# A change to a kernel

A Trainium2 kernel in Tile. Each change is traced through the code before it is run; then its result is given, and at the end why.

## The inputs

From the reference program:

~~~python
kernel_name = 'mk_conv_attn_hybrid_d2_conv_nchw128_f0d9c6'
~~~

The reference program's inputs, by name, type and shape:

~~~text
x: float32 [4, 128, 64, 64]
L0_conv_Wq: float32 [64, 128]
L0_conv_sq: float32 [64]
L0_conv_bq: float32 [64]
L0_conv_Wk: float32 [64, 128]
L0_conv_sk: float32 [64]
L0_conv_bk: float32 [64]
L0_conv_Wvg: float32 [256, 128]
L0_conv_svg: float32 [256]
L0_conv_bvg: float32 [256]
L0_conv_Wp: float32 [128, 128]
L0_conv_sp: float32 [128]
L0_conv_bp: float32 [128]
L1_attn_W: float32 [128, 128]
L1_attn_b: float32 [128]
L1_ffn_W: float32 [128, 128]
L1_ffn_V: float32 [128, 128]
L1_ffn_gamma: float32 [128]
L1_ffn_beta: float32 [128]
~~~

## The kernel

This version passes the check below. Parts that the changes do not touch are left out, as marked.

~~~python
# ... lines 1 to 5 stand in the diff
from concourse.masks import make_identity
from concourse._compat import with_exitstack
F32 = mybir.dt.float32
I32 = mybir.dt.int32
AF = mybir.ActivationFunctionType
ALU = mybir.AluOpType
AX = mybir.AxisListType
PSUM = bass.MemoryType.PSUM
DRAM = bass.MemoryType.DRAM
P = 128
B, C, N = 4, 128, 4096
DQ = 64
SCALE = DQ ** -0.5
GROUP = 4
NT = N // P
EPS_GN, EPS_LN, EPS_BN = 1e-5, 1e-5, 1e-5
QB = 512
NB = N // QB
NQ = QB // P
PAIRS = NT // 2
LAG = 2
SHIFT = 48.0
L, W = 32, 12
G = N // L
GB = QB // L
DEN_LO, DEN_HI = 2.0**-60, 2.0**100
TOL = 2.0**-18
SQ, BQ, SK, BK, SG, BG, GAMMA, BETA = range(8)
@with_exitstack
def conv_attn_hybrid_kernel(
    ctx: ExitStack,
    tc: tile.TileContext,
    x: bass.AP,
    wts: bass.AP,
    cols: bass.AP,
    rows: bass.AP,
    out: bass.AP,
):
# ... lines 44 to 49 stand in the diff
    wx_d = dram.tile([B, C, N], F32, name="wx_d")
    w = const.tile([P, 8 * P], F32, name="w")
    nc.sync.dma_start(w, wts)
    w_q, w_k, w_v, w_g, w_p, w_a, w_f, v_t = (w[:, bass.ts(i, P)] for i in range(8))
    par = const.tile([P, 8], F32, name="par")
    nc.sync.dma_start(par, cols)
    bpc = const.tile([P, 1], F32, name="bpc")
    nc.sync.dma_start(bpc, rows[3:4, :].rearrange("a p -> p a"))
    bc = const.tile([P, 4, P], F32, name="bc")
    for i in range(4):
        nc.sync.dma_start(bc[:, i, :], rows[i, :].partition_broadcast(P))
    def col(i):
        return par[:, i : i + 1]
    ident = const.tile([P, P], F32, name="ident")
    make_identity(nc, ident)
    gavg = const.tile([P, P], F32, name="gavg")
    nc.gpsimd.memset(gavg, 1.0 / GROUP)
    gview = gavg.rearrange("p (g c) -> p g c", c=GROUP)
# ... lines 68 to 71 left out
    nc.gpsimd.affine_select(
        out=gview, in_=gview, compare_op=ALU.is_ge, fill=0.0, base=GROUP - 1,
        pattern=[[GROUP, P // GROUP], [0, GROUP]], channel_multiplier=-1,
    )
    mhalf = const.tile([P, NQ], F32, name="mhalf")
    nc.gpsimd.memset(mhalf, -0.5)
    ones = const.tile([P, 1], F32, name="ones")
# ... lines 79 to 97 stand in the diff
        bad = const.tile([1, 1], I32, name="bad")
        n_ok = ps.tile([1, 1], F32, tag="f", name="n_ok")
        nc.tensor.matmul(n_ok, lhsT=par_ok[:, 0:1], rhs=ones, start=True, stop=True)
        nc.vector.tensor_scalar(bad, n_ok, P - 0.5, None, ALU.is_lt)
    again = nc.values_load(bad[0:1, 0:1], min_val=0, max_val=1, skip_runtime_bounds_check_because="a comparison gives 0 or 1")
    with tc.If(again > 0):
        general(
            tc, x, out, t2_d, wx_d,
            (w_q, w_k, w_vs, w_g, w_ps, w_a, w_f, v_t),
# ... lines 107 to 136 stand in the diff
                nonlocal o
                n, p, e, acc = fifo.popleft()
                if p == 0:
                    o = None
                o = weigh(o, n, p, e)
                if p == PAIRS - 1:
                    finish(n, o, acc)
# ... lines 144 to 158 stand in the diff
                        acc = accp.tile([P, 2, QB], F32, tag="acc", name="acc", bufs=2)
                        nc.vector.tensor_tensor(acc, first, e, ALU.add)
                    else:
                        nc.vector.tensor_tensor(acc, acc, e, ALU.add)
                    fifo.append((n, p, e, acc))
                    if len(fifo) > LAG:
# ... lines 165 to 171 stand in the diff
        def denominators(acc, at, rinv):
            nc.vector.tensor_tensor(acc[:, 0, :], acc[:, 0, :], acc[:, 1, :], ALU.add)
            m = ps_m.tile([P, NQ], F32, tag="m", name="md")
            for j in range(NQ):
                nc.tensor.matmul(
                    m[:, j : j + 1], lhsT=acc[:, 0, bass.ts(j, P)], rhs=ones,
                    start=True, stop=True,
# ... lines 179 to 182 left out
        def move(blocks, dst):
            nonlocal n_moves
            d = work.tile([P, 4, NQ, 32], F32, tag="d", name="d", bufs=2)
            nc.vector.transpose(d.rearrange("q a j i -> q j a i"), blocks)
            via = turn_d[n_moves % len(turn_d)]
# ... lines 188 to 192 left out
        def layernorm(src, dst):
            mv = stat.tile([P, NQ, 2], F32, tag="mv", name="mv")
            rstd = stat.tile([P, NQ], F32, tag="rstd", name="rstd")
            for j in range(NQ):
                s6 = stat.tile([P, 6], F32, tag="s6", name="s6")
                nc.vector.bn_stats(s6, src[j])
                nc.vector.bn_aggr(mv[:, j, :], s6)
            inv_sqrt(rstd, mv[:, :, 1], EPS_LN)
            for j in range(NQ):
                nc.vector.tensor_scalar(
                    dst[j], src[j], mv[:, j, 0:1], rstd[:, j : j + 1],
                    ALU.subtract, ALU.mult,
                )
        def tiles(t):
# ... lines 207 to 280 stand in the diff
                r = bass.ts(half, DQ)
                return k[r, bass.ts(p, P)], q[r, bass.ts(n, QB)]
            def weigh(o, n, p, e):
                if o is None:
                    o = [ps_o.tile([P, QB], F32, tag="o", name=f"o{r}") for r in range(2)]
                for h in range(2):
                    for r in range(2):
# ... lines 288 to 293 left out
            def finish(n, o, acc):
                cs, ts = bass.ts(n, QB), bass.ts(n, NQ)
                og = work.tile([P, QB], F32, tag="og", name="og")
                nc.scalar.copy(og, o[1])
                nc.vector.tensor_tensor(og, o[0], og, ALU.add)
                nc.vector.tensor_tensor(og, og, gate[:, cs], ALU.mult)
                rinv = stat.tile([P, NQ], F32, tag="rinv", name="rinv")
                xb = work.tile([P, QB], F32, tag="xb", name="xb")
                t = work.tile([P, 4, NQ, 32], F32, tag="t", name="t", bufs=2)
                yt = work.tile([P, 4, NQ, 32], F32, tag="h2", name="yt")
                ht = work.tile([P, 4, NQ, 32], F32, tag="th", name="ht")
                nc.sync.dma_start(xb, x[b, :, cs])
                nc.gpsimd.tensor_scalar(xb, xb, bpc, None, ALU.add)
                def sums():
                    denominators(acc, b * NT + n * NQ, rinv)
                    move(xb.rearrange("c (j f k) -> c j f k", j=NQ, f=4), t)
                def projection():
                    m = ps_m.tile([P, QB], F32, tag="m", name="mt")
                    nc.tensor.matmul(m, lhsT=wt["ps"], rhs=og, start=True, stop=True)
                    move(m.rearrange("c (j f k) -> c j f k", j=NQ, f=4), yt)
                def tokens():
                    for j in range(NQ):
                        nc.vector.scalar_tensor_tensor(
                            t[:, :, j, :], yt[:, :, j, :], rinv[:, j : j + 1], t[:, :, j, :],
                            ALU.mult, ALU.add,
                        )
                    nc.sync.dma_start(t_d[b, n], t)
                    layernorm(tiles(t), quarters(h[:, ts, :]))
                    move(h[:, ts, :].rearrange("q j (p i) -> q j p i", p=4), ht)
                def queries():
                    m = ps_m.tile([P, QB], F32, tag="m", name="mq")
                    nc.tensor.matmul(
# ... lines 326 to 344 stand in the diff
                    nc.tensor.matmul(
                        o, lhsT=h[:, NQ * a + 2 * i + half, :], rhs=e[:, half, :],
                        start=(a == n and i == 0 and half == 0),
# ... lines 348 to 354 stand in the diff
                for j in range(NQ):
                    nc.tensor.matmul(
                        ot, lhsT=h[:, NQ * n + j, :],
                        rhs=t[:, :, j, :, :].rearrange("q p k j -> q k p j"),
                        start=(j == 0), stop=(j == NQ - 1),
                    )
                nc.vector.tensor_reduce(
# ... lines 362 to 379 stand in the diff
                rinv = stat.tile([P, NQ], F32, tag="rinv", name="rinv")
                t = work.tile([P, 4, NQ, 32], F32, tag="t", name="t1", bufs=2)
                h2 = work.tile([P, NQ, C], F32, tag="h2", name="h2")
                th = work.tile([P, QB], F32, tag="th", name="th")
                t1 = work.tile([P, NQ, C], F32, tag="og", name="t1b")
                nc.sync.dma_start(t, t_d[b, n])
                def tokens():
                    at = (B + b) * NT + n * NQ
                    den = den_all[:, at : at + NQ]
                    nc.vector.tensor_reduce(den, slots[:, bass.ts(n, NQ), :], AX.X, ALU.add)
                    nc.vector.reciprocal(rinv, den)
                    m = ps_m.tile([P, NQ, P], F32, tag="m", name="mt")
                    for j in range(NQ):
                        nc.tensor.transpose(m[:, j, :], oacc[:, n, bass.ts(j, P)], ident)
                    for j in range(NQ):
                        nc.vector.scalar_tensor_tensor(
                            t1[:, j, :].rearrange("q (p i) -> q p i", p=4),
                            m[:, j, :].rearrange("q (p i) -> q p i", p=4), rinv[:, j : j + 1],
                            t[:, :, j, :], ALU.mult, ALU.add,
                        )
                    layernorm(quarters(t1), quarters(h2))
                def result():
                    m = ps_m.tile([P, QB], F32, tag="m", name="mr")
                    for j in range(NQ):
                        nc.tensor.transpose(m[:, bass.ts(j, P)], t1[:, j, :], ident)
                    t2 = work.tile([P, QB], F32, tag="xb", name="t2")
                    nc.scalar.copy(t2, m)
                    nc.sync.dma_start(t2_d[b, :, cs], t2)
                def turn():
                    m = ps_m.tile([P, QB], F32, tag="m", name="mh")
                    for j in range(NQ):
                        nc.tensor.transpose(m[:, bass.ts(j, P)], h2[:, j, :], ident)
                    nc.scalar.copy(th, m)
                def inputs():
# ... lines 414 to 431 stand in the diff
                        e = ep.tile([P, 2, QB], F32, tag="e", name="e")
                        for half in range(2):
                            at = NQ * a + 2 * i + half
                            nc.tensor.matmul(
                                ps[:, half, :], lhsT=qt[:, bass.ts(at, P)],
                                rhs=qt[:, bass.ts(n, QB)], start=True, stop=True,
                            )
                        for half in range(2):
                            at = NQ * a + 2 * i + half
                            nc.scalar.activation(
                                e[:, half, :], ps[:, half, :], AF.Exp, bias=shift,
                                accum_out=slots[:, at, n : n + 1],
# ... lines 444 to 449 left out
                        if o is None:
                            o = ps_o.tile([P, QB], F32, tag="o", name="o")
                        fifo.append((n, a, i, e, o))
                        clock += 1
                        if len(fifo) > LAG:
                            direct()
                            if a == n and i == 0:
# ... lines 457 to 464 stand in the diff
                                nc.sync.dma_start(
                                    t[bass.ts(f, 32), p], d[bass.ts(p, 32), f]
                                )
# ... lines 468 to 484 stand in the diff
    with ExitStack() as st:
        scan = st.enter_context(tc.tile_pool(name="scan", bufs=1))
        ps_r = st.enter_context(tc.tile_pool(name="ps_r", bufs=1, space=PSUM))
        t2 = scan.tile([P, B, N], F32, name="t2s")
        for b in range(B):
            nc.sync.dma_start(t2[:, b, :], t2_d[b])
        y = scan.tile([P, L // 2, B, G, 2], F32, name="y")
        state = scan.tile([P, B, G + 1], F32, name="state")
        nc.gpsimd.memset(state[:, :, 0:1], 0.0)
        HB = B // 2
        banks = [[ps_r.tile([P, 512], F32, tag=f"r{s}{i}", name="ps_r") for i in range(3)] for s in range(2)]
        for s in range(2):
            for i in range(3):
                nc.tensor.matmul(
                    banks[s][i][:, : HB * G], lhsT=ident, rhs=wxs[:, 0, :HB, :, 0],
                    start=True, stop=True, skip_group_check=True,
                )
        mv = scan.tile([P, 2], F32, name="bn_mv")
        nc.vector.bn_aggr(mv, bn_st.rearrange("p a b -> p (a b)"))
        gain = scan.tile([P, 1], F32, name="gain")
        inv_sqrt(gain, mv[:, 1:2], EPS_BN)
        nc.vector.tensor_mul(gain, gain, col(GAMMA))
        bias = scan.tile([P, 1], F32, name="bias")
        nc.vector.tensor_mul(bias, mv[:, 0:1], gain)
        nc.vector.tensor_sub(bias, col(BETA), bias)
        halves = [slice(s * HB, (s + 1) * HB) for s in range(2)]
        steps = list(range(L - W, L)) + list(range(L))
        def bank(k, s):
            return banks[s][k % 3][:, : HB * G].rearrange("p (b g) -> p b g", g=G)
        def at(tile_, i, bs):
            return tile_[:, i // 2, bs, :, i % 2]
        def preload(k):
            if k < len(steps):
                for s, bs in enumerate(halves):
                    nc.vector.tensor_scalar(bank(k, s), at(wxs, steps[k], bs), gain, None, ALU.mult)
        todo: deque = deque()
        preload(1)
        preload(2)
        for k, i in enumerate(steps):
            for s, bs in enumerate(halves):
                dst = state[:, bs, 1:] if k == W - 1 else at(y, i, bs)
                if k == 0:
                    nc.scalar.activation(dst, at(wxs, i, bs), AF.Sigmoid, bias=bias, scale=gain)
                    continue
                before = state[:, bs, :G] if k == W else at(y, i - 1, bs)
                nc.tensor.matmul(
                    bank(k, s), lhsT=wt["vt"], rhs=before, start=False, stop=True,
                    skip_group_check=True,
                )
                nc.scalar.activation(dst, bank(k, s), AF.Sigmoid, bias=bias)
            if k > 0:
                preload(k + 2)
            if k >= W:
                todo.extend((i - 3, b) for b in range(B) if i % 4 == 3)
                for j in range(len(todo) if i == L - 1 else min(1, len(todo))):
                    i0, b = todo.popleft()
                    to = t2[:, b, :].rearrange("p (g i s) -> p g i s", i=L // 2, s=2)
                    to = to[:, :, i0 // 2 : i0 // 2 + 2, :]
                    nc.vector.tensor_tensor(
                        to, to, y[:, i0 // 2 : i0 // 2 + 2, b, :, :].rearrange("p i g s -> p g i s"),
                        ALU.add,
                    )
                    if i0 == L - 4:
                        nc.sync.dma_start(out[b], t2[:, b, :])
        gap = scan.tile([P, B, G - 1], F32, name="gap")
        nc.vector.tensor_sub(gap, state[:, :, 1:G], at(y, L - 1, slice(0, B))[:, :, : G - 1])
        nc.vector.tensor_mul(gap, gap, gap)
        nc.vector.tensor_scalar(gap, gap, TOL * TOL, None, ALU.is_le)
        nc.vector.tensor_reduce(par_ok[:, 2:3], gap, AX.XY, ALU.min)
        nc.vector.tensor_mul(par_ok[:, 0:1], par_ok[:, 1:2], par_ok[:, 2:3])
    keep_ctx.close()
def general(tc, x, out, t2_d, wx_d, weights, col, par, bc, ident, gavg, inv_sqrt):
    nc = tc.nc
    w_q, w_k, w_vs, w_g, w_ps, w_a, w_f, v_t = weights
    QB = 256
    NQ = QB // P
    NB = N // QB
    KC = 1024
    NC = N // KC
    CS = 256
    LS = 128
    ctx = ExitStack()
    keep = ctx.enter_context(tc.tile_pool(name="gkeep", bufs=1))
    bn_st = keep.tile([P, B * NB, 6], F32, name="gbn_st")
    with ExitStack() as st:
        big = st.enter_context(tc.tile_pool(name="g_big", bufs=1))
        pp = st.enter_context(tc.tile_pool(name="g_pp", bufs=14))
        ptp = st.enter_context(tc.tile_pool(name="g_ptp", bufs=3))
        work = st.enter_context(tc.tile_pool(name="g_work", bufs=2))
        stat = st.enter_context(tc.tile_pool(name="g_stat", bufs=8))
        ps_s = st.enter_context(tc.tile_pool(name="g_ps_s", bufs=2, space=PSUM))
        ps_t = st.enter_context(tc.tile_pool(name="g_ps_t", bufs=2, space=PSUM))
        ps_o = st.enter_context(tc.tile_pool(name="g_ps_o", bufs=1, space=PSUM))
        ps_m = st.enter_context(tc.tile_pool(name="g_ps_m", bufs=1, space=PSUM))
        pending: deque = deque()
        def pop():
            if pending:
                pending.popleft()()
        def flush():
            while pending:
                pop()
        def attention(score_mm, scale, v, key_tile, finish):
            def scores(n, s):
                mx = stat.tile([P, NC], F32, tag="mx", name="mx")
                ls = stat.tile([P, NC], F32, tag="ls", name="ls")
                chunks = []
                for c in range(NC):
                    ps = ps_s.tile([P, 2, 512], F32, tag="s", name="ps")
                    for half in range(2):
                        lhsT, rhs = score_mm(n * NQ + s, c, half)
                        nc.tensor.matmul(ps[:, half, :], lhsT=lhsT, rhs=rhs, start=True, stop=True)
                    p = pp.tile([P, KC], F32, tag="p", name="p")
                    nc.vector.tensor_scalar(
                        p, ps.rearrange("p a b -> p (a b)"), scale, None, ALU.mult, ALU.max,
                        accum_out=mx[:, c : c + 1],
                    )
                    chunks.append(p)
                    pop()
                nmax = stat.tile([P, 1], F32, tag="nmax", name="nmax")
                nc.vector.tensor_reduce(nmax, mx, AX.X, ALU.max, negate=True)
                for c in range(NC):
                    nc.scalar.activation(
                        chunks[c], chunks[c], AF.Exp, bias=nmax, accum_out=ls[:, c : c + 1]
                    )
                rinv = stat.tile([P, 1], F32, tag="rinv", name="rinv")
                nc.vector.tensor_reduce(rinv, ls, AX.X, ALU.add)
                nc.vector.reciprocal(rinv, rinv)
                return chunks, rinv
            def weigh(o, probs, s, alone):
                pairs = [(c, j) for c in (2 * s, 2 * s + 1) for j in range(0, KC // P, 2)]
                ready: deque = deque()
                def products():
                    c, j, pt = ready.popleft()
# ... lines 618 to 623 left out
                for m, (c, j) in enumerate(pairs):
                    tp = ps_t.tile([P, 2, QB], F32, tag="t", name="tp")
                    for i in range(2):
                        for q in range(NQ):
                            nc.tensor.transpose(
                                tp[:, i, bass.ts(q, P)], probs[q][c][:, bass.ts(j + i, P)], ident
# ... lines 630 to 635 left out
                    ready.append((c, j, pt))
# ... lines 637 to 655 left out
        def layernorm(src, dst):
            mv = stat.tile([P, NQ, 2], F32, tag="mv", name="mv")
            rstd = stat.tile([P, NQ], F32, tag="rstd", name="rstd")
            for j in range(NQ):
                s6 = stat.tile([P, 6], F32, tag="s6", name="s6")
# ... lines 661 to 668 left out
        def group_norm(b):
            xb = big.tile([P, N], F32, tag="x", name="xb")
            for i in range(2):
                nc.sync.dma_start(xb[:, bass.ts(i, N // 2)], x[b, :, bass.ts(i, N // 2)])
            xg = big.tile([P, N], F32, tag="xg", name="xg")
            mv = stat.tile([P, 2], F32, tag="gmv", name="gmv")
            dev = stat.tile([P, 3], F32, tag="gdev", name="gdev")
            def stats():
                s6 = stat.tile([P, 8, 6], F32, tag="gs6", name="gs6", bufs=1)
                for i in range(8):
                    nc.vector.bn_stats(s6[:, i, :], xb[:, bass.ts(i, 512)])
                nc.vector.bn_aggr(mv, s6.rearrange("p a b -> p (a b)"))
            def mean():
                m = ps_m.tile([P, 1], F32, tag="m", name="gm")
                nc.tensor.matmul(m, lhsT=gavg, rhs=mv[:, 0:1], start=True, stop=True)
                nc.vector.tensor_copy(dev[:, 0:1], m)
                nc.vector.tensor_sub(dev[:, 1:2], mv[:, 0:1], dev[:, 0:1])
                nc.vector.scalar_tensor_tensor(
                    dev[:, 1:2], dev[:, 1:2], dev[:, 1:2], mv[:, 1:2], ALU.mult, ALU.add
                )
            def normalise():
                m = ps_m.tile([P, 1], F32, tag="m", name="gv")
                nc.tensor.matmul(m, lhsT=gavg, rhs=dev[:, 1:2], start=True, stop=True)
                nc.vector.tensor_copy(dev[:, 2:3], m)
                inv_sqrt(dev[:, 2:3], dev[:, 2:3], EPS_GN)
                nc.vector.tensor_scalar(
                    xg, xb, dev[:, 0:1], dev[:, 2:3], ALU.subtract, ALU.mult
                )
            return xb, xg, [stats, mean, normalise]
        def project(xg):
            q = big.tile([P, N], F32, tag="q", name="q")
            k = big.tile([P, N // 2], F32, tag="k", name="k")
            v = big.tile([P, NT, P], F32, tag="v", name="v")
            for ch in range(N // 512):
                cs = bass.ts(ch, 512)
                ps = ps_s.tile([P, 2, 512], F32, tag="s", name="pqk")
                nc.tensor.matmul(ps[:, 0, :], lhsT=w_q, rhs=xg[:, cs], start=True, stop=True)
                nc.tensor.matmul(ps[:, 1, :], lhsT=w_k, rhs=xg[:, cs], start=True, stop=True)
                nc.vector.tensor_scalar(
                    q[:, cs], ps[:, 0, :], col(SQ), col(BQ), ALU.mult, ALU.add
                )
                h = slice(0, DQ) if ch < 4 else slice(DQ, P)
                nc.vector.tensor_scalar(
                    k[h, bass.ts(ch % 4, 512)], ps[h, 1, :], par[h, SK : SK + 1],
                    par[h, BK : BK + 1], ALU.mult, ALU.add,
                )
                pv = ps_s.tile([P, 2, 512], F32, tag="s", name="pvg")
                for i in range(4):
                    nc.tensor.matmul(
                        pv[:, 0, bass.ts(i, P)], lhsT=xg[:, bass.ts(4 * ch + i, P)], rhs=w_vs,
                        start=True, stop=True,
                    )
                nc.tensor.matmul(pv[:, 1, :], lhsT=w_g, rhs=xg[:, cs], start=True, stop=True)
                vc = v[:, bass.ts(ch, 4), :]
                nc.vector.tensor_tensor(
                    vc, pv[:, 0, :].rearrange("p (i c) -> p i c", c=P),
                    bc[:, 1:2, :].to_broadcast([P, 4, P]), ALU.add,
                )
                nc.scalar.activation(vc, vc, AF.Sigmoid)
                nc.scalar.activation(
                    xg[:, cs], pv[:, 1, :], AF.Sigmoid, bias=col(BG), scale=col(SG)
                )
                pop()
            return q, k, v
        def layer0(xb, gate, q, k, v):
            t = big.tile([P, NT, C], F32, tag="t", name="t")
            h = big.tile([P, NT, C], F32, tag="h", name="h")
            qt = big.tile([P, N], F32, tag="qt", name="qt")
            def score_mm(i, c, half):
# ... lines 738 to 741 left out
            def finish(n, o, rinv):
                cs, ts = bass.ts(n, QB), bass.ts(n, NQ)
                og = work.tile([P, QB], F32, tag="og", name="og")
                nc.vector.tensor_tensor(og, o, gate[:, cs], ALU.mult)
                def tokens():
                    m = ps_m.tile([P, 2 * NQ, P], F32, tag="m", name="mt")
                    for j in range(NQ):
                        nc.tensor.transpose(m[:, j, :], xb[:, bass.ts(n * NQ + j, P)], ident)
                    for j in range(NQ):
                        nc.tensor.matmul(
                            m[:, NQ + j, :], lhsT=og[:, bass.ts(j, P)], rhs=w_ps,
                            start=True, stop=True,
                        )
                    nc.vector.tensor_tensor(
                        t[:, ts, :], m[:, :NQ, :], bc[:, 3:4, :].to_broadcast([P, NQ, P]), ALU.add
                    )
                    for j in range(NQ):
                        tj = t[:, n * NQ + j, :]
                        nc.vector.scalar_tensor_tensor(
                            tj, m[:, NQ + j, :], rinv[j], tj, ALU.mult, ALU.add
                        )
                    layernorm(t[:, ts, :], h[:, ts, :])
                ht = work.tile([P, QB], F32, tag="ht", name="ht")
                def turn():
                    m = ps_m.tile([P, QB], F32, tag="m", name="mh")
                    for j in range(NQ):
                        nc.tensor.transpose(m[:, bass.ts(j, P)], h[:, n * NQ + j, :], ident)
                    nc.scalar.copy(ht, m)
                def queries():
                    m = ps_m.tile([P, QB], F32, tag="m", name="mq")
                    nc.tensor.matmul(m, lhsT=w_a, rhs=ht, start=True, stop=True)
                    nc.vector.tensor_copy(qt[:, cs], m)
                pending.extend([tokens, turn, queries])
            attention(score_mm, SCALE, v, key_tile, finish)
            return t, h, qt
        def layer1(b, t, h, qt):
            def score_mm(i, c, half):
# ... lines 779 to 781 left out
            def finish(n, o, rinv):
                cs, ts = bass.ts(n, QB), bass.ts(n, NQ)
                og = work.tile([P, QB], F32, tag="og", name="oa")
                nc.vector.tensor_copy(og, o)
                h2 = work.tile([P, NQ, C], F32, tag="h2", name="h2")
                th = work.tile([P, 2, QB], F32, tag="th", name="th")
                def tokens():
                    m = ps_m.tile([P, NQ, P], F32, tag="m", name="mt")
                    for j in range(NQ):
                        nc.tensor.transpose(m[:, j, :], og[:, bass.ts(j, P)], ident)
                    for j in range(NQ):
                        tj = t[:, n * NQ + j, :]
                        nc.vector.scalar_tensor_tensor(
                            tj, m[:, j, :], rinv[j], tj, ALU.mult, ALU.add
                        )
                    layernorm(t[:, ts, :], h2)
                def turn():
                    m = ps_m.tile([P, 2, QB], F32, tag="m", name="mh")
                    for j in range(NQ):
                        nc.tensor.transpose(m[:, 0, bass.ts(j, P)], t[:, n * NQ + j, :], ident)
                        nc.tensor.transpose(m[:, 1, bass.ts(j, P)], h2[:, j, :], ident)
                    nc.scalar.copy(th, m)
                    nc.sync.dma_start(t2_d[b, :, cs], th[:, 0, :])
                def inputs():
                    m = ps_m.tile([P, QB], F32, tag="m", name="mw")
                    nc.tensor.matmul(m, lhsT=w_f, rhs=th[:, 1, :], start=True, stop=True)
                    wx = work.tile([P, QB], F32, tag="wx", name="wx")
                    nc.vector.tensor_copy(wx, m)
                    nc.vector.bn_stats(bn_st[:, b * NB + n, :], wx)
                    nc.sync.dma_start(wx_d[b, :, cs], wx)
                pending.extend([tokens, turn, inputs])
            attention(score_mm, 1.0, h, key_tile, finish)
        xb, xg, steps = group_norm(0)
        pending.extend(steps)
        flush()
        for b in range(B):
            q, k, v = project(xg)
            flush()
            t, h, qt = layer0(xb, xg, q, k, v)
            if b + 1 < B:
                xb, xg, steps = group_norm(b + 1)
# ... lines 823 to 825 left out
    scan = ctx.enter_context(tc.tile_pool(name="g_scan", bufs=2))
    ps_r = ctx.enter_context(tc.tile_pool(name="g_ps_r", bufs=2, space=PSUM))
    mv = keep.tile([P, 2], F32, name="gbn_mv")
# ... lines 829 to 833 left out
    for ck in range(N // CS):
        cs = bass.ts(ck, CS)
        wx = scan.tile([P, B, CS], F32, tag="wx", name="wxc")
# ... lines 837 to 845 left out
        for part in range(CS // LS):
            ps = ps_r.tile([P, LS, B], F32, tag="r", name="ps_r")
            nc.tensor.matmul(
                ps, lhsT=ident, rhs=wn[:, bass.ts(part, LS), :], start=True, stop=False,
# ... lines 850 to 862 left out
def kernel(**inputs):
# ... lines 864 to 891 left out
    for name, a in given.items():
        a = _np.ascontiguousarray(a)
        arrays[f"in_{name}_dram"] = a
        args.append(nc.dram_tensor(f"in_{name}_dram", a.shape, _mybir.dt.from_np(a.dtype), kind="ExternalInput").ap())
    args.append(nc.dram_tensor("out_0_dram", (B, C, N), F32, kind="ExternalOutput").ap())
# ... lines 897 to 900 left out
~~~

## The check

Each version is built for the chip and then run in the instruction-level simulator with its race detector on. The run must end, and the outputs must be finite and agree with the reference within bounds. A version can fail by a data race, a semaphore race, a deadlock, NaN or inf, wrong values, a read of memory that it has not written, or a refusal by the build. The simulator fills memory that was never written with NaN and refuses most reads of bytes that still belong to an earlier tile. Tile gives a tile its slot at its first write; tiles of one tag take their slots in the order in which the code first writes them, while other ready work may be reordered; a deadlock over slots is found when the kernel is built. The race detector takes semaphore waits and drains, with what follows from them, as order. Queue order serves between TensorE's matmuls and transposes, except in the row-tile case below; on another engine it does not order a compute instruction's write after an earlier compute instruction's read, whatever the distance. It also counts as data races, when nothing orders them, two engines on one PSUM bank and 32-partition quadrant, reads included; two matmuls from different row tiles of one tiling mode into one bank and quadrant; and two Pool instructions in which different Q7 cores both read or both write the same 16 partitions, the cores being counted from each operand's start partition. A wait on an engine's compute instruction covers its earlier compute instructions. Most reads of SBUF or PSUM bytes last written under another tensor's name are refused, padding included.

## Change 1, to the kernel above

~~~diff
--- before.py
+++ after.py
@@ -1,5 +1,6 @@
 from collections import deque
 from contextlib import ExitStack
+from functools import partial
 import concourse.bass as bass
 import concourse.tile as tile
 from concourse import mybir
@@ -44,6 +45,7 @@
     nc = tc.nc
     const = ctx.enter_context(tc.tile_pool(name="const", bufs=1))
     dram = ctx.enter_context(tc.tile_pool(name="dram", bufs=1, space=DRAM))
+    wxs_d = dram.tile([B, P, L // 2, G, 2], F32, name="wxs_d")
     t_d = dram.tile([B, NB, P, 4, NQ, 32], F32, name="t_d")
     turn_d = [dram.tile([P, 4, NQ, 32], F32, name=f"turn{i}_d") for i in range(8)]
     t2_d = dram.tile([B, C, N], F32, name="t2_d")
@@ -79,19 +81,20 @@
     nc.gpsimd.memset(ones, 1.0)
     shift = const.tile([P, 1], F32, name="shift")
     nc.gpsimd.memset(shift, -SHIFT)
-    w_vs = const.tile([P, P], F32, name="w_vs")
-    nc.vector.tensor_mul(w_vs, w_v, bc[:, 0, :])
-    w_ps = const.tile([P, P], F32, name="w_ps")
-    nc.vector.tensor_mul(w_ps, w_p, bc[:, 2, :])
+    nc.vector.tensor_mul(w_v, w_v, bc[:, 0, :])
+    nc.vector.tensor_mul(w_p, w_p, bc[:, 2, :])
+    w_vs, w_ps = w_v, w_p
+    par2 = const.tile([P, 2], F32, name="par2")
+    nc.vector.tensor_scalar(par2, par[:, SG : BG + 1], 0.5, None, ALU.mult)
     def inv_sqrt(dst, var, eps):
         n = dst.shape[1]
         nc.gpsimd.tensor_scalar(dst, var, eps, None, ALU.add)
         nc.gpsimd.tensor_tensor(dst, dst, mhalf[:, :n], ALU.pow)
     par_ok = const.tile([P, 4], F32, name="par_ok")
     fast(
-        tc, x, out, t_d, t2_d, turn_d,
+        tc, x, out, t_d, t2_d, wxs_d, turn_d,
         dict(qk=w[:, DQ : DQ + P], vs=w_vs, g=w_g, ps=w_ps, a=w_a, f=w_f, vt=v_t),
-        col, par, bpc, bc, ident, gavg, ones, shift, inv_sqrt, par_ok,
+        col, par, par2, bpc, bc, ident, gavg, ones, shift, inv_sqrt, par_ok,
     )
     with ExitStack() as st:
         ps = st.enter_context(tc.tile_pool(name="ps_f", bufs=1, space=PSUM))
@@ -107,30 +110,32 @@
             col, par, bc, ident, gavg, inv_sqrt,
         )
 def fast(
-    tc, x, out, t_d, t2_d, turn_d, wt, col, par, bpc, bc, ident, gavg, ones, shift, inv_sqrt, par_ok
+    tc, x, out, t_d, t2_d, wxs_d, turn_d, wt, col, par, par2, bpc, bc, ident, gavg, ones,
+    shift, inv_sqrt, par_ok,
 ):
     nc = tc.nc
     keep_ctx = ExitStack()
     keep = keep_ctx.enter_context(tc.tile_pool(name="keep", bufs=1))
-    wxs = keep.tile([P, L // 2, B, G, 2], F32, name="wxs")
     bn_st = keep.tile([P, B * NB, 6], F32, name="bn_st")
     den_all = keep.tile([P, 2 * B * NT], F32, name="den_all")
     with ExitStack() as st:
         big = st.enter_context(tc.tile_pool(name="big", bufs=1))
-        ep = st.enter_context(tc.tile_pool(name="ep", bufs=5))
+        ep = st.enter_context(tc.tile_pool(name="ep", bufs=4))
         accp = st.enter_context(tc.tile_pool(name="accp", bufs=1))
         work = st.enter_context(tc.tile_pool(name="work", bufs=1))
         stat = st.enter_context(tc.tile_pool(name="stat", bufs=4))
         ps_s = st.enter_context(tc.tile_pool(name="ps_s", bufs=2, space=PSUM))
         ps_o = st.enter_context(tc.tile_pool(name="ps_o", bufs=3, space=PSUM))
         ps_m = st.enter_context(tc.tile_pool(name="ps_m", bufs=1, space=PSUM))
+        ahead: deque = deque()
         pending: deque = deque()
         def nothing():
             pass
-        def flush():
-            while pending:
+        done = set()
+        def flush(until=None):
+            while pending and until not in done:
                 pending.popleft()()
-        def attention(score_mm, bias, scale, weigh, finish):
+        def attention(score_mm, bias, scale, weigh, finish, need):
             fifo: deque = deque()
             o = None
             def pop():
@@ -144,15 +149,13 @@
             for n in range(NB):
                 acc = first = None
                 for p in range(PAIRS):
+                    need(n, p)
                     ps = ps_s.tile([P, 2, QB], F32, tag="s", name="ps")
                     for h in range(2):
                         lhsT, rhs = score_mm(n, p, h)
                         nc.tensor.matmul(ps[:, h, :], lhsT=lhsT, rhs=rhs, start=True, stop=True)
                     e = ep.tile([P, 2, QB], F32, tag="e", name="e")
-                    if bias is None:
-                        nc.scalar.activation(e, ps, AF.Exp, scale=scale)
-                    else:
-                        nc.scalar.activation(e, ps, AF.Exp, bias=bias, scale=scale)
+                    nc.scalar.activation(e, ps, AF.Exp, scale=scale)
                     if p == 0:
                         first = e
                     elif p == 1:
@@ -165,7 +168,9 @@
                         pop()
                         if p == 0:
                             pop()
-                    if p % 2 == 0 and pending:
+                    if ahead:
+                        ahead.popleft()()
+                    elif pending and (p % 2 == 0 or len(pending) > 6):
                         pending.popleft()()
             while fifo:
                 pop()
@@ -207,74 +212,88 @@
             return [t[:, :, j, :] for j in range(NQ)]
         def quarters(t):
             return [t[:, j, :].rearrange("q (p i) -> q p i", p=4) for j in range(NQ)]
-        def group_norm(b):
-            xg = big.tile([P, N], F32, tag="xg", name="xg")
+        def prepare(b, bank):
+            nxt = keep.tile([P, 4 * N], F32, tag="next", name="nxt")
+            xg, q = nxt[:, :N], nxt[:, N : 2 * N]
+            v = nxt[:, 2 * N : 3 * N].rearrange("p (t c) -> p t c", c=P)
+            k = nxt[:, 3 * N : 3 * N + N // 2]
+            mv = stat.tile([P, 2], F32, tag="gmv", name="gmv", bufs=2)
+            dev = stat.tile([P, 3], F32, tag="gdev", name="gdev", bufs=2)
+            s6 = stat.tile([P, 8, 6], F32, tag="gs6", name="gs6", bufs=1)
             for i in range(4):
                 nc.sync.dma_start(xg[:, bass.ts(i, N // 4)], x[b, :, bass.ts(i, N // 4)])
-            mv = stat.tile([P, 2], F32, tag="gmv", name="gmv")
-            dev = stat.tile([P, 3], F32, tag="gdev", name="gdev")
-            s6 = stat.tile([P, 8, 6], F32, tag="gs6", name="gs6", bufs=1)
-            for i in range(8):
-                nc.vector.bn_stats(s6[:, i, :], xg[:, bass.ts(i, 512)])
-            nc.vector.bn_aggr(mv, s6.rearrange("p a b -> p (a b)"))
-            m = ps_m.tile([P, 1], F32, tag="m", name="gm")
-            nc.tensor.matmul(m, lhsT=gavg, rhs=mv[:, 0:1], start=True, stop=True)
-            nc.vector.tensor_copy(dev[:, 0:1], m)
-            nc.vector.tensor_sub(dev[:, 1:2], mv[:, 0:1], dev[:, 0:1])
-            nc.vector.scalar_tensor_tensor(
-                dev[:, 1:2], dev[:, 1:2], dev[:, 1:2], mv[:, 1:2], ALU.mult, ALU.add
-            )
-            m = ps_m.tile([P, 1], F32, tag="m", name="gv")
-            nc.tensor.matmul(m, lhsT=gavg, rhs=dev[:, 1:2], start=True, stop=True)
-            nc.vector.tensor_copy(dev[:, 2:3], m)
-            inv_sqrt(dev[:, 2:3], dev[:, 2:3], EPS_GN)
-            for i in range(4):
-                xs = xg[:, bass.ts(i, N // 4)]
+            def stats(i):
+                for j in range(2 * i, 2 * i + 2):
+                    nc.vector.bn_stats(s6[:, j, :], xg[:, bass.ts(j, 512)])
+            def mean():
+                nc.vector.bn_aggr(mv, s6.rearrange("p a b -> p (a b)"))
+                m = ps_m.tile([P, 1], F32, tag="m", name="gm")
+                nc.tensor.matmul(m, lhsT=gavg, rhs=mv[:, 0:1], start=True, stop=True)
+                nc.vector.tensor_copy(dev[:, 0:1], m)
+                nc.vector.tensor_sub(dev[:, 1:2], mv[:, 0:1], dev[:, 0:1])
+                nc.vector.scalar_tensor_tensor(
+                    dev[:, 1:2], dev[:, 1:2], dev[:, 1:2], mv[:, 1:2], ALU.mult, ALU.add
+                )
+            def variance():
+                m = ps_m.tile([P, 1], F32, tag="m", name="gv")
+                nc.tensor.matmul(m, lhsT=gavg, rhs=dev[:, 1:2], start=True, stop=True)
+                nc.vector.tensor_copy(dev[:, 2:3], m)
+                inv_sqrt(dev[:, 2:3], dev[:, 2:3], EPS_GN)
+            def normalise(i):
+                xs = xg[:, bass.ts(i, N // 8)]
                 nc.vector.tensor_scalar(
                     xs, xs, dev[:, 0:1], dev[:, 2:3], ALU.subtract, ALU.mult
                 )
-            return xg
-        def project(xg):
-            q = big.tile([P, N], F32, tag="q", name="q")
-            k = big.tile([P, N // 2], F32, tag="k", name="k")
-            v = big.tile([P, NT, P], F32, tag="v", name="v")
-            for ch in range(N // 512):
+            def queries_keys(ch):
                 cs = bass.ts(ch, 512)
-                ps = ps_s.tile([P, 2, 512], F32, tag="s", name="pqk")
-                nc.tensor.matmul(ps[:, 0, :], lhsT=wt["qk"], rhs=xg[:, cs], start=True, stop=True)
+                m = bank("pqk")
+                nc.tensor.matmul(m, lhsT=wt["qk"], rhs=xg[:, cs], start=True, stop=True)
                 lo, hi = slice(0, DQ), slice(DQ, P)
                 nc.vector.tensor_scalar(
-                    q[lo, cs], ps[lo, 0, :], par[lo, SQ : SQ + 1], par[lo, BQ : BQ + 1],
+                    q[lo, cs], m[lo, :], par[lo, SQ : SQ + 1], par[lo, BQ : BQ + 1],
                     ALU.mult, ALU.add,
                 )
                 nc.scalar.activation(
-                    q[hi, cs], ps[lo, 0, :], AF.Identity, bias=par[lo, BQ : BQ + 1],
+                    q[hi, cs], m[lo, :], AF.Identity, bias=par[lo, BQ : BQ + 1],
                     scale=par[lo, SQ : SQ + 1],
                 )
                 nc.vector.tensor_scalar(
-                    k[lo if ch < 4 else hi, bass.ts(ch % 4, 512)], ps[hi, 0, :],
+                    k[lo if ch < 4 else hi, bass.ts(ch % 4, 512)], m[hi, :],
                     par[hi, SK : SK + 1], par[hi, BK : BK + 1], ALU.mult, ALU.add,
                 )
-                pv = ps_s.tile([P, 2, 512], F32, tag="s", name="pvg")
+            def values(ch):
+                m = bank("pv")
                 for i in range(4):
                     nc.tensor.matmul(
-                        pv[:, 0, bass.ts(i, P)], lhsT=xg[:, bass.ts(4 * ch + i, P)], rhs=wt["vs"],
+                        m[:, bass.ts(i, P)], lhsT=xg[:, bass.ts(4 * ch + i, P)], rhs=wt["vs"],
                         start=True, stop=True,
                     )
-                nc.tensor.matmul(pv[:, 1, :], lhsT=wt["g"], rhs=xg[:, cs], start=True, stop=True)
                 vc = v[:, bass.ts(ch, 4), :]
                 nc.vector.tensor_tensor(
-                    vc, pv[:, 0, :].rearrange("p (i c) -> p i c", c=P),
+                    vc, m.rearrange("p (i c) -> p i c", c=P),
                     bc[:, 1:2, :].to_broadcast([P, 4, P]), ALU.add,
                 )
-                nc.scalar.activation(vc, vc, AF.Sigmoid)
+                nc.scalar.activation(vc, vc, AF.Tanh, scale=0.5)
+                nc.vector.tensor_scalar(vc, vc, 0.5, 0.5, ALU.mult, ALU.add)
+            def gate(ch):
+                cs = bass.ts(ch, 512)
+                m = bank("pg")
+                nc.tensor.matmul(m, lhsT=wt["g"], rhs=xg[:, cs], start=True, stop=True)
                 nc.scalar.activation(
-                    xg[:, cs], pv[:, 1, :], AF.Sigmoid, bias=col(BG), scale=col(SG)
-                )
-                if pending:
-                    pending.popleft()()
-            return q, k, v
-        def layer0(b, gate, q, k, v):
+                    xg[:, cs], m, AF.Tanh, bias=par2[:, 1:2], scale=par2[:, 0:1]
+                )
+                nc.vector.tensor_scalar(xg[:, cs], xg[:, cs], 0.5, 0.5, ALU.mult, ALU.add)
+            norm = [partial(stats, i) for i in range(4)] + [mean, variance]
+            chunks = []
+            for i in range(4):
+                pair = (i, i + 4)
+                chunks.append(
+                    [partial(normalise, c) for c in pair] + [partial(queries_keys, c) for c in pair]
+                    + [partial(values, c) for c in pair]
+                )
+            gates = [partial(gate, c) for c in range(8)]
+            return (xg, q, k, v), norm, chunks, gates
+        def layer0(b, gate, q, k, v, need):
             h = big.tile([P, NT, C], F32, tag="h", name="h")
             qt = big.tile([P, N], F32, tag="qt", name="qt")
             def score_mm(n, p, half):
@@ -326,19 +345,21 @@
                         m, lhsT=wt["a"], rhs=ht.rearrange("c f j k -> c j f k"), start=True, stop=True
                     )
                     nc.scalar.copy(qt[:, cs], m)
+                    done.add((b, n))
                 pending.extend([sums, projection, nothing, tokens, nothing, queries])
-            attention(score_mm, None, SCALE, weigh, finish)
+            attention(score_mm, None, SCALE, weigh, finish, need)
             return h, qt
         def layer1(b, h, qt):
-            oacc = big.tile([P, NB, QB], F32, tag="q", name="oacc")
-            dd = [big.tile([P, 2, NQ, NQ, NQ, 32], F32, tag="v", name="dd")]
-            tt = [big.tile([P, 2, NQ, NQ, NQ, 32], F32, tag="xg", name="tt"),
-                  big.tile([P, 1, NQ, NQ, NQ, 32], F32, tag="k", name="tt1")]
-            slots = accp.tile([P, NT, NB], F32, tag="acc", name="slots", bufs=2)
+            oacc = big.tile([P, NB, QB], F32, tag="oacc", name="oacc")
+            dd = big.tile([P, 2, NQ, NQ, NQ, 32], F32, tag="dd", name="dd")
+            tt = big.tile([P, 3, NQ, NQ, NQ, 32], F32, tag="tt", name="tt")
+            slots = accp.tile([P, NT, NB], F32, tag="slots", name="slots", bufs=2)
             fifo: deque = deque()
             turned: deque = deque()
             clock = 0
             n_turned = 0
+            parts = [0] * NB
+            begun = set()
             def direct():
                 n, a, i, e, o = fifo.popleft()
                 for half in range(2):
@@ -348,7 +369,7 @@
                         stop=(a == 0 and i == 1 and half == 1),
                     )
                 if a == 0 and i == 1:
-                    close(n, o)
+                    part(n, o)
             def reversed_products():
                 _, n, a, t = turned.popleft()
                 ot = ps_o.tile([P, QB], F32, tag="o", name="ot")
@@ -362,18 +383,18 @@
                     slots[:, bass.ts(n, NQ), a], t.rearrange("q p b k j -> q b p (k j)"),
                     AX.XY, ALU.add,
                 )
-                if n == NB - 1:
-                    nc.vector.tensor_copy(oacc[:, a, :], ot)
+                part(a, ot)
+                count(n)
+            def part(n, o):
+                if n in begun:
+                    nc.vector.tensor_tensor(oacc[:, n, :], oacc[:, n, :], o, ALU.add)
                 else:
-                    nc.vector.tensor_tensor(oacc[:, a, :], oacc[:, a, :], ot, ALU.add)
-                if a == 0:
-                    finish(n)
-            def close(n, o):
-                if n == NB - 1:
                     nc.vector.tensor_copy(oacc[:, n, :], o)
-                else:
-                    nc.vector.tensor_tensor(oacc[:, n, :], oacc[:, n, :], o, ALU.add)
-                if n == 0:
+                begun.add(n)
+                count(n)
+            def count(n):
+                parts[n] += 1
+                if parts[n] == NB:
                     finish(n)
             def finish(n):
                 cs = bass.ts(n, QB)
@@ -414,18 +435,21 @@
                     m = ps_m.tile([P, QB], F32, tag="m", name="mw")
                     nc.tensor.matmul(m, lhsT=wt["f"], rhs=th, start=True, stop=True)
                     nc.vector.bn_stats(bn_st[:, b * NB + n, :], m)
-                    nc.vector.tensor_copy(
-                        wxs[:, :, b, bass.ts(n, GB), :],
-                        m.rearrange("p (g i s) -> p i g s", i=L // 2, s=2),
-                    )
+                    m = m.rearrange("p (g i s) -> p i g s", i=L // 2, s=2)
+                    if b == B - 1:
+                        nc.vector.tensor_copy(wxs[:, :, b, bass.ts(n, GB), :], m)
+                    else:
+                        wx = work.tile([P, L // 2, GB, 2], F32, tag="wx", name="wx")
+                        nc.vector.tensor_copy(wx, m)
+                        nc.sync.dma_start(wxs_d[b, :, :, bass.ts(n, GB), :], wx)
                 pending.extend([tokens, result, turn, inputs])
-            for n in range(NB - 1, -1, -1):
+            for n in [NB - 2, NB - 1] + list(range(NB - 3, -1, -1)):
                 o = None
+                flush((b, n))
                 for a in range(n, -1, -1):
                     if a < n:
-                        d = dd[0][:, n_turned % 2]
-                        k3 = n_turned % 3
-                        t = tt[0][:, k3] if k3 < 2 else tt[1][:, 0]
+                        d = dd[:, n_turned % 2]
+                        t = tt[:, n_turned % 3]
                         n_turned += 1
                     for i in range(2):
                         ps = ps_s.tile([P, 2, QB], F32, tag="s", name="ps")
@@ -457,8 +481,10 @@
                                 direct()
                         if turned and turned[0][0] <= clock:
                             reversed_products()
-                        elif pending:
+                        if pending:
                             pending.popleft()()
+                        elif ahead:
+                            ahead.popleft()()
                     if a < n:
                         for p in range(NQ):
                             for f in range(NQ):
@@ -468,17 +494,37 @@
                         turned.append((clock + 4, n, a, t))
             while fifo:
                 direct()
-            while turned:
-                reversed_products()
+            pending.extend([reversed_products] * len(turned))
+        def own_bank(name):
+            return ps_m.tile([P, 512], F32, tag="m", name=name)
+        def score_bank(name):
+            return ps_s.tile([P, 2, 512], F32, tag="s", name=name)[:, 0, :]
+        parts0, norm, chunks, gates = prepare(0, score_bank)
+        for work_ in norm + chunks[0]:
+            work_()
+        ahead.extend(sum(chunks[1:], []) + gates)
+        n_ahead = len(ahead)
+        wxs = None
+        def need(n, p):
+            if n == 0:
+                while p // 4 > 0 and n_ahead - len(ahead) < 6 * (p // 4):
+                    ahead.popleft()()
         for b in range(B):
-            xg = group_norm(b)
-            q, k, v = project(xg)
-            flush()
-            h, qt = layer0(b, xg, q, k, v)
-            flush()
+            xg, q, k, v = parts0
+            h, qt = layer0(b, xg, q, k, v, need)
+            need = lambda n, p: None
+            if b < B - 1:
+                parts0, norm, chunks, gates = prepare(b + 1, own_bank)
+                ahead.extend(norm + sum(chunks, []) + gates)
+            else:
+                wxs = keep.tile([P, L // 2, B, G, 2], F32, tag="next", name="wxs")
+                for i in range(B - 1):
+                    nc.sync.dma_start(wxs[:, :, i, :, :], wxs_d[i])
             layer1(b, h, qt)
+            while ahead:
+                ahead.popleft()()
         flush()
-        ok = big.tile([P, 2, 2 * B * NT], F32, tag="k", name="ok")
+        ok = big.tile([P, 2, 2 * B * NT], F32, tag="oacc", name="ok")
         nc.vector.tensor_scalar(ok[:, 0, :], den_all, DEN_LO, None, ALU.is_ge)
         nc.vector.tensor_scalar(ok[:, 1, :], den_all, DEN_HI, None, ALU.is_le)
         nc.vector.tensor_reduce(par_ok[:, 1:2], ok.rearrange("p a b -> p (a b)"), AX.X, ALU.min)
~~~

### Trace

Step 1. Inventory, in diff order.
- `partial` is imported.
- `wxs_d` is a new DRAM tile [B, P, 16, G, 2].
- `w_v` and `w_p` are scaled in place; `par2` [P,2] is added; `fast` takes two more arguments.
- `wxs` leaves the head of `keep`; `ep` drops from 5 to 4 buffers; the deque `ahead`, the set `done` and `flush(until)` appear.
- `attention` gains `need`, and its closure popping changes.
- `group_norm`/`project` become `prepare`, which fills one `next`-tagged tile `nxt` [P, 4N]; the Sigmoids become Tanh.
- `layer0` marks `done`. In `layer1`, `oacc`, `dd`, `tt` and `slots` get their own tags, parts are counted, and the order of n becomes 6, 7, 5..0.
- `inputs` stages through `wx` and `wxs_d`; leftover `reversed_products` go to `pending`.
- The driver loop prefetches the next batch; `ok` moves to tag `oacc`.

Step 2. Does SBUF still hold it? Bytes per partition, in the attention phase:
- const about 7424 (`w` 4096, `bc` 2048, `ident` and `gavg` 1024, small tiles);
- keep 65536 + 768 + 1024 = 67328;
- big: `h`, `qt`, `oacc`, `dd` at 16384 each, plus `tt` 24576 = 90112;
- ep 16384; accp 8192 + 2048 = 10240;
- work: `d` 4096, `t` 4096, five tags of 2048 = 18432; stat about 832.

The sum is 210752, against about 212,800. The old version had 1024 more in const, 4096 more in ep, the same 90112 in big, and lacked `wx` and the separate `slots`, so it was about 1 KiB larger. The scan phase loses the two const weight copies. PSUM stays 4 + 3 + 1 banks. Space is no obstacle.

Step 3. Arithmetic of the new gates. sigmoid(z) = 0.5·tanh(z/2) + 0.5. For v the scale is 0.5. For the gate, `par[:, SG : BG + 1]` is columns 4 and 5, so `par2[:, 0:1]` = SG/2 and `par2[:, 1:2]` = BG/2, and they are used as scale and bias in that order. The in-place `w_v` covers columns 256..383 of `w`, disjoint from `qk` at 64..191, and `general` receives the scaled view. Values agree.

Step 4. Are q, k and v written before batch 0 reads them? `chunks[0]` covers 512-blocks 0 and 4. `ahead` holds 18 + 8 = 26 closures. Pair p reads k columns p·128 in both halves, hence blocks p//4 and 4 + p//4. At p=4, four closures have been popped and `need` pops to 6; at p=8, 10 goes to 12; at p=12, 16 goes to 18. Each group of six is one chunk list, so q, k and v of those blocks exist. After (0,15) 22 are gone: gates 0..3. `finish(0)` is traced at (1,0) through the second `pop()`, and reads gate block 0. The last gates go by (1,3), before `finish(1)` at (2,0). The body of `weigh` is partly left out, so its v index is not seen; the pairing of blocks i and i+4 fits k's layout. `gate` overwrites xg only after that block's q, k and v closures, so every read there has its writer.

Step 5. Can `acc`, with two slots, be starved while `ahead` has priority? `finish(0)` queues six closures at (1,0); `ahead` ends at (1,3); even p from 4 to 14 give six pops. `acc` of n=2 is written at (2,1), after `sums` of n=0. In later batches eight even p serve six closures. No cycle.

Step 6. `nxt` has one slot. Batch b+1's load is traced after `layer0(b)` returns. Are there later readers of the old tile? `while fifo: pop()` has run every `weigh`, and the `finish` body multiplies by `gate[:, cs]` immediately, not in a queued closure; the queued ones use `og`, `xb` and `acc`. So every old reader precedes the load.

Step 7. Is counting in `layer1` right? Block n gets one direct part, 7−n reversed parts through `part(a, ot)`, and n through `count(n)`: 8 = NB. `begun` picks copy or add, so starting at n=6 is safe. `flush((b, n))` runs until `queries` of that block has been traced; with n=6 first, blocks 0..6 of `qt` and `h` are complete because `pending` is FIFO; n=7 flushes again. `t` slot n_turned%3: an entry is due four steps later, at the end of the second block after its own, before the third block rewrites that slot.

Step 8. The riskiest question: the full flushes are gone, so layer1 tails enter the next `layer0`, sharing one-slot tags `og`, `xb`, `h2`, `th` and the single `m` bank. If layer1 `tokens` wrote `m` and then needed the `og` slot held by a layer0 tile whose `projection` needs `m`, the build would deadlock.

The tail must be counted. (2,0) is appended at clock C and is due at C+4, the last step of n=1. It calls `finish(2)`, and `tokens` pops in that step; n=0's two steps pop `result` and `turn`. (1,0), appended at C+4, is not due by C+6. So `pending` = [inputs(2), reversed_products].

In the next `layer0`: p=0 pops inputs; p=2 pops the reversed product, which completes both 0 and 1 and queues eight closures. p=3 leaves 7 and p=4 leaves 6 (length above 6, then even), and p=6,8,10,12,14 leave one: the last `inputs`. At (1,0) layer0's `finish(0)` writes `og` and `xb`; their former readers, in `result`, are already traced, and `h2`'s in `turn`. The remaining `inputs` reads only `th`, which layer0 rewrites later in `tokens`. No crossing occurs.

Step 9. Other carried state. Old `h` and `tt` are read at p=2, before new `h` appears in n=1. `ot` takes the third `ps_o` slot beside the two `o` tiles, and is read at once. `oacc` is read by `tokens` within n=0, long before the next `layer1`. Each `bank` closure finishes with its PSUM tile inside itself, so the single `m` bank cannot be held across closures. Four `e` slots: e(p) needs e(p−4), weighed at step p−2.

Step 10. `wxs` for b=3 takes the `next` slot after `layer0(3)`. `wxs_d[2]` must be complete: batch 2's last `inputs` is traced at (1,0) of `layer0(3)`, before the three loads. Column b=3 is written directly by `inputs`, so all 16384 elements are written under the name `wxs`. The closure reads `fast`'s variable, assigned before `layer1(3)`. `wx` [P,16,16,2] matches the 512 columns of `m`. Both DMAs take their partitions from dim 0, as the Trainium skill's DMA page requires.

Step 11. End: the last `flush()` with `until=None` drains everything, `finish(0)` and `finish(1)` included, so `den_all`, `bn_st` and `t2_d` are complete before `ok` and the scan. `ok` needs 2048 bytes in the 16384-byte `oacc` slot.

Step 12. Weighing: no fault is found on any printed line. The riskiest access is layer0's `og` write at (1,0) of batches 1 to 3, closed by `elif pending and (p % 2 == 0 or len(pending) > 6)`, which drains layer1's `result` first. A slot deadlock would be the likeliest miss. The forecast is that the version passes.

Verdict before the run: it passes the check (chance of passing: 83 in 100).

### Result

The version passed the check. It also gave the right result on a Trainium2 chip.

## Why change 1 passed

A near version read memory that it had not written, or went out of bounds:

~~~text
RuntimeError: Attempt to read data for sbuf tensor slots_2113 (id: 279) accessed memory that's partially uninitialized
~~~

From that version to this one:

~~~diff
--- before.py
+++ after.py
@@ -360,4 +360,5 @@
             n_turned = 0
             parts = [0] * NB
+            begun = set()
             def direct():
                 n, a, i, e, o = fifo.popleft()
@@ -384,11 +385,15 @@
                 )
                 part(a, ot)
+                count(n)
             def part(n, o):
-                if parts[n] == 0:
+                if n in begun:
+                    nc.vector.tensor_tensor(oacc[:, n, :], oacc[:, n, :], o, ALU.add)
+                else:
                     nc.vector.tensor_copy(oacc[:, n, :], o)
-                else:
-                    nc.vector.tensor_tensor(oacc[:, n, :], oacc[:, n, :], o, ALU.add)
+                begun.add(n)
+                count(n)
+            def count(n):
                 parts[n] += 1
-                if parts[n] == NB - n:
+                if parts[n] == NB:
                     finish(n)
             def finish(n):
~~~

The easiest place to break is when `finish(n)` fires. Its `tokens` sums `slots[:, bass.ts(n, NQ), :]` over all eight columns. Column a with a < n of block n is written only by the `tensor_reduce` in `reversed_products` for (n, a); the other columns come from `accum_out=slots[:, at, n : n + 1]`.

The new `count(n)` after `part(a, ot)` counts those n reductions too: 1 direct + (7 − n) reversed parts + n reductions = 8, tested by `if parts[n] == NB:`.

The near version counted only sums into `oacc` and fired at `parts[n] == NB - n`. For n=7 that is 1, its direct part alone. `direct()` closes it one step after the last score of (7,0), since the next block's first step calls it a second time under `if a == n and i == 0:`, while the (7,0) reduction is due four steps after, so `tokens` could read column 0 unwritten. Its message, a partially uninitialized read of `slots_2113`, fits; that block 7 was the reader is likely, since the message names no block.

`begun` separates copy-or-add from the counter, because `count(n)` may now raise `parts[n]` without writing `oacc`. The deciding rule, no read of unwritten memory, comes from the check and the message.

The trace in hindsight. The forecast was right. Step 7 decided it: its count 1 + (7 − n) + n = 8 = NB is correct, and `begun` picks copy or add as stated. It did not say what the n extra counts protect, the columns of `slots` that `tokens` reads, so the real risk is closed only in part. Step 12 instead ranked a slot deadlock as the likeliest miss. The recounts hold: 210752 bytes, 26 closures, 22 gone after pair 15, eight queued at p=2 and one left at (1,0). The pass settles the doubt in step 4, whose v index in `weigh` rested on left-out lines, for this checker and for the reported chip run.

To carry over. When a completion counter replaces a fixed finishing order, list every buffer the finishing step reads (here `oacc` and `slots` among them) and check that each writer of each one is counted or is traced before the count can be full.
